# A change to a kernel

A Trainium2 kernel in raw Bass. Each change is traced through the code before it is run; then its result is given, and at the end why.

## The inputs

From the reference program:

~~~python
kernel_name = 'mk_macaron_d2_jaxref_r8_38a9f0'
~~~

The reference program's inputs, by name, type and shape:

~~~text
L0_attn_x: float32 [4, 512, 128]
L0_attn_w_attn: float32 [256, 128]
L0_attn_b_attn: float32 [256]
L0_attn_w_k2: float32 [128, 128]
L0_attn_b_k2: float32 [128]
L0_attn_w_proj: float32 [128, 128]
L0_attn_b_proj: float32 [128]
L0_ffn_W1: float32 [512, 128]
L0_ffn_b1: float32 [512]
L0_ffn_W2: float32 [128, 512]
L0_ffn_b2: float32 [128]
L1_attn_W_attn: float32 [128, 384]
L1_attn_b_attn: float32 [384]
L1_attn_W_proj: float32 [128, 128]
L1_attn_b_proj: float32 [128]
L1_ffn_Wr: float32 [128, 8]
L1_ffn_W1: float32 [8, 128, 512]
L1_ffn_W2: float32 [8, 512, 128]
~~~

## The kernel

This version passes the check below. Parts that the changes do not touch are left out, as marked.

~~~python
from contextlib import ExitStack
import numpy as np
import concourse.bass as bass
from concourse import mybir
F32 = mybir.dt.float32
F32R = mybir.dt.float32r
BF16 = mybir.dt.bfloat16
I32 = mybir.dt.int32
ALU = mybir.AluOpType
ACT = mybir.ActivationFunctionType
AX = mybir.AxisListType
P = 128
D = 128
B, T = 4, 512
NT = T // P
H, HD = 16, 8
HL = 4
NS = H // HL
VW = 32
FF = 512
NF = FF // P
E, CAP = 8, B * T // 8
LG = 256
FE = 512
NG = CAP // P
NTOK = B * T
LN_EPS = 1e-5
DEN_EPS = 1e-6
SCALE = 1.0 / np.sqrt(HD)
# ... lines 30 to 35 stand in the diff
    p = np.arange(P)[:, None]
    f = np.arange(P)[None, :]
    parts = {
        "ident": (p == f),
        "key_before": (p < f),
        "key_upto": (p <= f),
        "add_q": np.where(f > p, MASKED, 0.0),
        "add_k": np.where(p > f, MASKED, 0.0),
        "same_head": (p // HD == f // HD),
        "same_head_v": (p // HD == np.arange(H * VW)[None, :] // VW),
        "ones": np.ones((P, P)),
# ... lines 47 to 52 stand in the diff
    for name, a in parts.items():
        CONST_COLS[name] = (col, col + a.shape[1])
        col += a.shape[1]
    return np.concatenate([np.asarray(a, np.float32) for a in parts.values()], axis=1)
CONSTS = constants()
SEMS = """held loaded experts_loaded first_loaded xt_low w_abs w_sum w_scale w_half w_low
w_tern zeroed pad_zero stats moments var_eps rstd normed xt_mm xt_ready x2_mm x2_ready ffn_h ffn_act
ffn_out ffn_base ffn_x x_in0 x_in1 x_in2 x_in3 qkv_mm proj_evac split_hi split_lo q_kept k_kept xset0 xset1 mset0 mset1 v_kept v_in ma_q ma_k
ma_hi ma_lo mq_kept mk_kept state_in ka_t_mm ka_tok v_aug smax_mm smax_red max_t
max_t_evac st_mm exp_done pv_mm y_evac y_t rcp y_norm err err_pad ma_mm ma_masked
# ... lines 63 to 70 stand in the diff
EXP_PAIRS = [(kt, qt) for kt in range(NT) for qt in range(kt, NT)]
DIAGONAL = [EXP_PAIRS.index((t, t)) for t in range(NT)]
# ... lines 73 to 75 left out
def build(nc, x_in, bias_cols, w_attn_t, w_k2_t, w_proj_t, b_proj, w1_t, w2_t, b2,
          l1_w, l1_bv, l1_wp, l1_bp, wr, mw1, mw2, consts, out):
    ctx = ExitStack()
    with ctx:
        def sb(name, shape, dt=F32):
            return ctx.enter_context(nc.sbuf_tensor("sb_" + name, shape, dt))
        def psum(name, shape):
# ... lines 83 to 89 stand in the diff
        accum = [psum(f"accum{i}", [P, 512]) for i in range(2)]
        turn = [psum(f"turn{i}", [P, 512]) for i in range(2)]
        max_banks = [turn[1], accum[1]]
        cst = sb("cst", [P, CONSTS.shape[1]])
        def const(name):
            a, b = CONST_COLS[name]
            return cst[:, a:b]
        ident = const("ident")
# ... lines 98 to 115 left out
        values_of = [sb(f"values_{i}", [P, NT, D]) for i in range(2)]
# ... lines 117 to 120 left out
        with nc.sbuf_tensor("sb_xsets", [P, 2, T], F32R) as x_sets:
            pass
        with nc.sbuf_tensor("sb_v_high", [P, 2, T], F32) as v_high:
# ... lines 124 to 127 left out
        mv = [sb(f"mv_{i}", [P, NT, 2]) for i in range(2)]
        ve = [sb(f"ve_{i}", [P, NT]) for i in range(2)]
        rstd = [sb(f"rstd_{i}", [P, NT]) for i in range(2)]
        qf = sb("qf", [P, T])
        kf = sb("kf", [P, T])
        yT = w1
        qs = sb("qs", [P, 2, T], F32R)
        ks = sb("ks", [P, 2, T], F32R)
        kaf = sb("kaf", [P, T])
        with nc.sbuf_tensor("sb_qa_pad", [P, H, T], F32R) as qa_pad:
# ... lines 138 to 150 stand in the diff
            pass
        banks = sb("work", [P, NPAIR, 512])
        work = banks[:, 0:8].rearrange("p (n a) c -> p n a c", a=2)
        tmp = banks[:, 8]
        spare_bank = banks[:, 9]
        hidden_acts = [h_act, h_too]
        qfs, kfs = feat[:, 0], feat[:, 1]
        y_ar = sb("y_ar", [P, NT, D])
        y_tmp = [sb(f"y_tmp{i}", [P, T]) for i in range(2)]
        def tokens(a):
# ... lines 161 to 167 stand in the diff
        mneg = sb("mneg", [P, NT, H])
        mT = qs[0:H, 0]
        rcp = sb("rcp", [P, NT * H])
        r8 = [sb(f"r8_{i}", [P, NT, E]) for i in range(6)]
        r1 = [sb(f"r1_{i}", [P, NT]) for i in range(9)]
        onehot_bf = sb("onehot_bf", [P, NT, E], BF16)
# ... lines 174 to 193 stand in the diff
        k_scr = dram("k_scr", [B, H, 4, HD, T])
# ... lines 195 to 202 stand in the diff
            return scr.rearrange("b h c d t -> (b h) c d t")[:, 3]
        def head_rows(scr, b, h, n):
            return scr[b, h].rearrange("c d t -> (c d) t")[0:n]
        def set_rows(scr, b, hs):
            return scr[b, HL * hs:HL * hs + HL].rearrange("h c d t -> (h c d) t")
# ... lines 208 to 211 left out
        def bc(ap, n):
            return ap.unsqueeze(1).broadcast_to([P, n, ap.shape[1]])
        def norm_first(b):
            return b + B * (b // B)
        def norm_second(b):
            return b + B * (b // B) + B
        def norm_of_entry(b):
            return 4 * B + b
        def norm_of_exit(b):
            return 5 * B + b
# ... lines 222 to 225 left out
        def hold(eng, sem, value):
            eng.wait_ge(sem, value)
            eng.sem_inc(s["held"], 1)
        block = ctx.enter_context(nc.Block())
        @block.sync
        def _(sp):
            sp.dma_start(x[0][:], tile_rows(x_in, 0)).then_inc(x_loaded[0], 16)
# ... lines 233 to 240 left out
            for n, (dst, src) in enumerate(loads):
                if n == FIRST_LOADS:
                    sp.dma_start(x[1][:], tile_rows(x_in, 1)).then_inc(x_loaded[1], 16)
                sp.dma_start(dst, src).then_inc(s["loaded"] if n >= FIRST_LOADS else s["first_loaded"], 16)
            for b in range(2, B):
                sp.dma_start(x[b][:], tile_rows(x_in, b)).then_inc(x_loaded[b], 16)
            sp.wait_ge(s["zeroed"], 1)
            zero = e_pad[:].rearrange("p t h v -> p (t h v)")
            by_set = last_rows(k_scr).rearrange("(s h) d t -> s h d t", h=HL)
            for dst in (last_rows(q_scr), last_rows(mk_scr), last_rows(k_scr)[:, 1:HD]):
# ... lines 251 to 260 stand in the diff
                for c, part in enumerate(order):
                    sp.dma_start(scr[:, c], hi_lo[:, part, :].bitcast(F32)).then_inc(kept, 16)
            def load_exp_set(b, hs):
                i, done = hs % 2, s[f"xset{hs % 2}"]
                for hl in range(HL):
                    sp.dma_start(ring[VW * hl:VW * hl + 3 * HD, i, hl].bitcast(F32),
                                 head_rows(q_scr, b, HL * hs + hl, 3 * HD)).then_inc(done, 16)
                sp.dma_start(x_sets[:, i].bitcast(F32), set_rows(k_scr, b, hs)).then_inc(done, 16)
            def load_max_set(b, hs):
                i, done = hs % 2, s[f"mset{hs % 2}"]
                for hl in range(HL):
                    sp.dma_start(ring[VW * hl:VW * hl + 3 * HD, 2 + i, hl].bitcast(F32),
                                 head_rows(k_scr, b, HL * hs + hl, 3 * HD)).then_inc(done, 16)
# ... lines 274 to 294 left out
            def max_row(b, hs):
                sp.dma_start(ring[3 * HD:3 * HD + 1, hs % 2].bitcast(F32),
                             mT[HL * hs:HL * hs + HL].bitcast(F32)).then_inc(s[f"xset{hs % 2}"], 16)
            def keep_values(b):
# ... lines 299 to 301 left out
                sp.dma_start(v_scr[b].rearrange("(t p) d -> p t d", p=P), values_of[b % 2][:]).then_inc(s["v_kept"], 16)
            def keep_softmax(b):
                hold(sp, s["split_lo"], 2 * b + 1)
                stack(qs, q_scr[b], s["q_kept"], (0, 1, 0))
                hold(sp, s["split_lo"], 2 * b + 2)
                stack(ks, k_scr[b], s["k_kept"], (0, 0, 1))
            def keep_features(b):
                hold(sp, s["ma_lo"], 2 * b + 1)
# ... lines 310 to 316 stand in the diff
            hold(sp, s["q_kept"], 48)
            hold(sp, s["k_kept"], 48)
# ... lines 319 to 346 left out
            for b in range(B):
# ... lines 348 to 358 left out
                        load_exp_set(b + 1, hs + 2 - NS)
                if b + 1 < B:
# ... lines 361 to 389 stand in the diff
                stack(qs, mq_scr[b], s["l1_qkept"], (0, 1, 0))
                hold(sp, s["l1_klo"], b + 1)
                stack(ks, mk_scr[b], s["l1_kkept"], (0, 0, 1))
            def load_l1(b, half):
                hold(sp, s["l1_qkept"], 48 * b + 48)
                hold(sp, s["l1_kkept"], 48 * b + 48)
# ... lines 396 to 407 left out
            for b in range(B):
                if b + 1 < B:
                    load_l1(b + 1, 0)
                if b + 2 < B:
# ... lines 412 to 424 stand in the diff
            pool.memset(e_pad[:], 0.0).then_inc(s["zeroed"], 1)
            pool.memset(v_next[:], 1.0).then_inc(s["zeroed"], 1)
            pool.memset(carry[:], 0.0).then_inc(s["zeroed"], 1)
            pool.memset(ring[:].bitcast(F32), 0.0).then_inc(s["zeroed"], 1)
            def rsqrt(r, i=0):
                hold(pool, s["moments"], NT * r + NT)
                pool.tensor_scalar(ve[i][:], mv[i][:, :, 1], LN_EPS, None, ALU.add).then_inc(s["var_eps"], 1)
                pool.wait_ge(s["var_eps"], r + 1)
                pool.tensor_tensor(rstd[i][:], ve[i][:], const("minus_half"), ALU.pow).then_inc(s["rstd"], 1)
            def add_bias(r, b, row, done):
                pool.wait_ge(s["normed"], NT * r + NT)
                pool.tensor_tensor(x[b][:], x[b][:], bc(rows[:, row, :], NT), ALU.add).then_inc(done, 1)
# ... lines 437 to 458 stand in the diff
            def low_features(b):
                low(s["ma_lo"], qaf[b][:], qfs, s["ma_hi"], 2 * b + 1)
# ... lines 461 to 468 left out
            def values(b):
                pool.wait_ge(s["pv_mm"], STEPS * b)
                pool.wait_ge(s["v_in"], 16 * b + 16)
                pool.tensor_copy(v_aug[:].rearrange("p t h v -> p (t h) v")[:, :, 0:HD],
                                 values_of[b % 2][:].rearrange("p t (h d) -> p (t h) d", d=HD)).then_inc(s["v_aug"], 1)
            def errors(b, hs):
# ... lines 475 to 477 left out
                value, answer = (a[:].rearrange("p t (s h d) -> p s t h d", s=NS, h=HL)[:, hs] for a in (v_next, y_ar))
# ... lines 479 to 496 left out
            pool.tensor_scalar(cols[:, NF + 5:NF + 6], cols[:, NF + 2:NF + 3], MA_SCALE, None, ALU.mult).then_inc(s["bias_prep"], 1)
            pool.tensor_copy(spare[:], const("spare_slot")).then_inc(s["bias_prep"], 1)
# ... lines 499 to 503 left out
            pool.memset(v_aug[:], 0.0).then_inc(s["zeroed"], 1)
            pool.wait_ge(s["zeroed"], 5)
            pool.memset(v_aug[:, :, :, HD:HD + 1], 1.0).then_inc(s["zeroed"], 1)
# ... lines 507 to 510 left out
            pool.memset(qa_pad[:].bitcast(F32), 0.0).then_inc(s["zeroed"], 1)
            pool.wait_ge(s["zeroed"], 6)
# ... lines 513 to 515 left out
            rsqrt(norm_first(2 * B - 1), (B - 1) % 2)
            add_bias(norm_first(2 * B - 1), B - 1, 0, s["ffn_base"])
# ... lines 518 to 525 stand in the diff
            pool.wait_ge(s["ffn_out"], 2 * B)
            for a in (h_act[:], v_low[:], v_high[:]):
                pool.memset(a, 0.0).then_inc(s["zeroed"], 1)
# ... lines 529 to 546 stand in the diff
            for b in range(B):
                if b + 2 < B:
# ... lines 549 to 572 stand in the diff
                act.wait_ge(s["xt_mm"], f + 1)
# ... lines 574 to 683 left out
            def relu_experts(m):
                def rows_in(n):
                    act.wait_ge(s["xg_t"], n + 1)
                    if n >= 2:
                        act.wait_ge(s["h_mm"], n - 1)
                    act.copy(y_tmp[n % 2][:, 0:CAP], turn[n % 2][:, 0:CAP]).then_inc(s["xg_evac"], 1)
# ... lines 690 to 756 left out
                attend(b)
            answers_turned(B - 1)
            turned_exit(B - 1)
            router_exp(2 * B - 1)
            act.wait_ge(s["scattered"], 16 * NT * 2 * B)
            relu_experts(1)
        @block.vector
        def _(dve):
            def moments(r, src, i=0):
                for t in range(NT):
                    dve.bn_stats(stats[i][:, t, :], src[:, t, :]).then_inc(s["stats"], 1)
                hold(dve, s["stats"], NT * r + NT)
                for t in range(NT):
                    dve.bn_aggr(mv[i][:, t, :], stats[i][:, t, :]).then_inc(s["moments"], 1)
# ... lines 771 to 777 stand in the diff
                normalise(r, src, dst, r % 2)
            def low(f):
                dve.wait_ge(s["xt_ready"], f + 1)
# ... lines 781 to 790 stand in the diff
                lg = bank[:, LG:LG + NT * E].rearrange("p (t e) -> p t e", e=E)
# ... lines 792 to 794 left out
                dve.tensor_tensor(r8[0][:], lg, r1[0][:].unsqueeze(2).broadcast_to([P, NT, E]), ALU.subtract).then_inc(s["lg_sub"], 1)
                dve.wait_ge(s["lg_sub"], r + 1)
                dve.scalar_tensor_tensor(out=r8[2][:].rearrange("p t e -> p (t e)"), in0=r8[0][:].rearrange("p t e -> p (t e)"),
                                         scalar=0.0, in1=const("down"), op0=ALU.is_ge, op1=ALU.mult).then_inc(s["top_cand"], 1)
# ... lines 799 to 804 left out
            def place(r, b, bank, places):
                dve.wait_ge(s["lg_exp"], r + 1)
                dve.tensor_reduce(r1[2][:], r8[1][:], AX.X, ALU.add).then_inc(s["top_sum"], 1)
# ... lines 808 to 812 left out
                dve.tensor_tensor(r8[4][:], rk, bc(carry[:], NT), ALU.add).then_inc(s["rank_a"], 1)
                dve.wait_ge(s["rank_a"], r + 1)
                dve.tensor_tensor(carry[:], carry[:], total, ALU.add).then_inc(s["rank_b"], 1)
                dve.tensor_tensor(r8[4][:], r8[4][:], r8[3][:], ALU.mult).then_inc(s["rank_c"], 1)
                dve.tensor_tensor(r8[5][:].rearrange("p t e -> p (t e)"), r8[3][:].rearrange("p t e -> p (t e)"),
                                  const("slot_base"), ALU.mult).then_inc(s["rank_c"], 1)
                dve.wait_ge(s["rank_c"], 2 * r + 2)
                dve.tensor_reduce(r1[4][:], r8[4][:], AX.X, ALU.add).then_inc(s["rank_d"], 1)
                dve.tensor_reduce(r1[5][:], r8[5][:], AX.X, ALU.add).then_inc(s["rank_d"], 1)
                dve.wait_ge(s["rank_d"], 2 * r + 2)
                dve.tensor_scalar(r1[6][:], r1[4][:], float(CAP), None, ALU.is_lt).then_inc(s["rank_e"], 1)
# ... lines 824 to 832 stand in the diff
                dve.tensor_tensor(places, r1[7][:], spare[:], ALU.add).then_inc(s["rank_j"], 1)
                dve.tensor_scalar(spare[:], spare[:], float(T), None, ALU.add).then_inc(s["rank_b"], 1)
# ... lines 835 to 839 left out
            def query_features(b):
                dve.scalar_tensor_tensor(out=qaf[b][:], in0=qf[:], scalar=0.02, in1=qf[:],
                                         op0=ALU.mult, op1=ALU.min).then_inc(s["ma_q"], 1)
# ... lines 843 to 855 left out
            def before_attention(b):
# ... lines 857 to 863 stand in the diff
                if b >= 2:
                    dve.wait_ge(s["v_kept"], 16 * b - 16)
                normalise(n, x[b], values_of[b % 2], n % 2)
# ... lines 867 to 888 left out
            def attention(b):
# ... lines 890 to 907 left out
                for n in range(2 * NT):
# ... lines 909 to 911 left out
                    dve.tensor_tensor(work[:, n % 4].rearrange("p a (h q) -> p (a h) q", h=HL),
                                      pair[n % 2][:].rearrange("p a (h q) -> p (a h) q", h=HL),
                                      bc(const("key_before"), 2 * HL), ALU.mult).then_inc(s["ma_masked"], 1)
                    if n % 2 == 1 and n // 2 < NT - 1:
                        dve.wait_ge(s["kv_mm"], (NT - 1) * b + n // 2 + 1)
                        dve.tensor_tensor(kv[:, n // 2, :], turn[0][:, 0:D], const("same_head"), ALU.mult).then_inc(s["kv_evac"], 1)
                dve.wait_ge(s["ym_mm"], NT * b + NT)
                dve.wait_ge(s["yar_evac"], b + 1)
                dve.scalar_tensor_tensor(out=yT[:], in0=accum[0][:], scalar=SCALE, in1=y_tmp[0][:],
                                         op0=ALU.mult, op1=ALU.add).then_inc(s["y_sum"], 1)
# ... lines 922 to 924 left out
                dve.wait_ge(s["attn_base"], b + 1)
# ... lines 926 to 933 stand in the diff
                    low(B + b + 2)
                if b:
                    place(b - 1, b - 1, accum[1], slot_all[:, NT * (b - 1):NT * b])
            dve.wait_ge(x_loaded[0], 16)
# ... lines 938 to 940 left out
            for i, w in enumerate((w1[:], w2_flat)):
                dve.tensor_reduce(wst[:, i:i + 1], w, AX.X, ALU.add, apply_absolute_value=True).then_inc(s["w_abs"], 1)
            normalise(0, x[0], xn_first[0])
            dve.wait_ge(s["w_sum"], 1)
            dve.tensor_scalar(wst[:, 2:4], turn[1][:, 0:2], 1.0 / (FF * D), 1e-8, ALU.mult, ALU.max).then_inc(s["w_scale"], 1)
            dve.wait_ge(s["w_scale"], 1)
            dve.tensor_scalar(wst[:, 4:6], wst[:, 2:4], 0.5, None, ALU.mult).then_inc(s["w_half"], 1)
            dve.tensor_scalar(wst[:, 6:8], wst[:, 2:4], -0.5, None, ALU.mult).then_inc(s["w_half"], 1)
# ... lines 949 to 956 left out
            dve.wait_ge(x_loaded[1], 16)
            norm(1, x[1], xn_first[1])
            for dst, name in ((ident_bf, "ident"), (add_q_bf, "add_q"), (add_k_bf, "add_k"),
                              (before_bf, "key_before"), (ones_bf, "ones")):
                dve.tensor_copy(dst[:], const(name)).then_inc(s["consts_bf"], 1)
            low(1)
# ... lines 963 to 969 stand in the diff
            maxima(0, 12, 16)
# ... lines 971 to 983 left out
            def relu_experts(m):
                for e in range(E):
                    n = E * m + e
                    dve.wait_ge(s["h_mm"], n + 1)
# ... lines 988 to 1002 stand in the diff
            def least(b, i):
                dve.wait_ge(s["l1_z"], 2 * b + i + 1)
                dve.tensor_scalar((tmp, spare_bank)[i], (qf, kf)[i][:], 0.0, None, ALU.min).then_inc(s["l1_min"], 1)
            def feature(b, i):
                dve.wait_ge(s["l1_exp"], 2 * b + i + 1)
                if i:
                    dve.wait_ge(s["l1_kt"], b)
                dve.scalar_tensor_tensor(out=(qaf[b], kaf)[i][:], in0=(qf, kf)[i][:], scalar=0.0, in1=(tmp, spare_bank)[i],
                                         op0=ALU.max, op1=ALU.add).then_inc(s["l1_feat"], 1)
            def split_keys(b):
                dve.wait_ge(s["l1_feat"], 2 * b + 2)
                dve.wait_ge(s["l1_kkept"], 48 * b)
                dve.tensor_copy(ks[:, 0, :], kaf[:]).then_inc(s["l1_khi"], 1)
                dve.wait_ge(s["l1_khi"], b + 1)
                dve.tensor_tensor(ks[:, 1, :], kaf[:], ks[:, 0, :].bitcast(F32), ALU.subtract).then_inc(s["l1_klo"], 1)
            def values(b):
                dve.wait_ge(s["l1_mm"], 3 * b + 3)
# ... lines 1020 to 1024 left out
                    dve.tensor_tensor(half[:, :, :, 0:HD], full[:, 2 * i:2 * i + 2], bias, ALU.add).then_inc(s["l1_vaug"], 1)
            def mask(b, t):
                for pr in range(2):
# ... lines 1028 to 1031 left out
                    dve.tensor_tensor(work[:, n % 4].rearrange("p a (h q) -> p (a h) q", h=HL),
                                      pair[n % 2][:].rearrange("p a (h q) -> p (a h) q", h=HL),
                                      bc(const("key_upto"), 2 * HL), ALU.mult).then_inc(s["l1_masked"], 1)
            def state(b, t):
# ... lines 1036 to 1040 left out
                dve.tensor_tensor(kv1[n % 2].rearrange("p (s c) -> p s c", s=NS), accum[1][:, 0:P].unsqueeze(1).broadcast_to([P, NS, P]),
                                  const("same_head_v").rearrange("p (s c) -> p s c", s=NS), ALU.mult).then_inc(s["l1_kvev"], 1)
            def divide(b, t):
# ... lines 1044 to 1046 left out
                dve.tensor_scalar(rcp[:, 0:H], y[:, :, HD], DEN_EPS, None, ALU.add).then_inc(s["l1_den"], 1)
                dve.wait_ge(s["l1_den"], g + 1)
                dve.reciprocal(rcp[:, H:2 * H], rcp[:, 0:H]).then_inc(s["l1_rcp"], 1)
                dve.wait_ge(s["l1_rcp"], g + 1)
                dve.tensor_tensor(y_ar[:, t, :].rearrange("p (h d) -> p h d", d=HD), y[:, :, 0:HD],
                                  rcp[:, H:2 * H].unsqueeze(2).broadcast_to([P, H, HD]), ALU.mult).then_inc(s["l1_yn"], 1)
# ... lines 1053 to 1064 stand in the diff
                enters = b + 2 < B
                mask(b, 1)
# ... lines 1067 to 1092 left out
                    state(b + 1, 0)
                divide(b, 3)
# ... lines 1095 to 1105 stand in the diff
                for i in range(2):
                    feature(b, i)
                split_keys(b)
# ... lines 1109 to 1115 stand in the diff
            normalise_exit(B - 1)
# ... lines 1117 to 1128 stand in the diff
                return pe.matmul(dst, lhsT, rhs, start=start, stop=stop, skip_group_check=True)
            def tile(a, t):
# ... lines 1131 to 1137 stand in the diff
                turn_tiles(turn[0], src).then_inc(s["xt_mm"], 1)
            def turn_second(f, src):
                pe.wait_ge(s["normed"], NT * norm_second(f) + NT)
                turn_tiles(turn[0], src).then_inc(s["x2_mm"], 1)
# ... lines 1142 to 1155 left out
            def output(f, between=None):
                if f:
                    pe.wait_ge(s["ffn_x"], f)
# ... lines 1159 to 1290 left out
            def attention(b):
# ... lines 1292 to 1323 left out
                for t in range(NT):
                    if t < NT - 1:
                        if t:
                            pe.wait_ge(s["kv_evac"], (NT - 1) * b + t)
                        mm(turn[0][:, 0:D], ka_tok[b][:, t, :], err[:, t, :], start=t == 0, stop=True).then_inc(s["kv_mm"], 1)
# ... lines 1329 to 1333 left out
            def after_attention(b):
                f = B + b
                output(f)
# ... lines 1337 to 1343 stand in the diff
                    logits(b - 1, f - 1, accum[1], xnT[(b - 1) % 2])
                if b + 2 < B:
# ... lines 1346 to 1367 left out
            pe.wait_ge(s["ffn_x"], B)
# ... lines 1369 to 1374 left out
            attention_out(B - 1)
            turn_first(B + 1, xn_third[1])
# ... lines 1377 to 1383 stand in the diff
            ranks(B - 1, accum[1])
            def experts(m):
                def turn_rows(e):
                    n = E * m + e
                    pe.wait_ge(xg_loaded[n % 4], 16 * (n // 4 + 1))
# ... lines 1389 to 1395 stand in the diff
                    pe.wait_ge(s["xg_evac"], n + 1)
                    if n >= 2:
                        pe.wait_ge(s["h_relu_v"], n - 1)
                        pe.wait_ge(s["h_relu_a"], n - 1)
                    for fb in range(NF):
                        last = mm(pair[n % 2][:, fb // 2, (fb % 2) * CAP:(fb % 2 + 1) * CAP],
                                  tile(mw1_sb[:, e, :], fb), y_tmp[n % 2][:, 0:CAP])
                    last.then_inc(s["h_mm"], 1)
                def down(e):
                    n = E * m + e
                    pe.wait_ge(s["h_relu_a"], n + 1)
                    pe.wait_ge(s["h_relu_v"], n + 1)
                    if n >= 2:
                        pe.wait_ge(s["ye_evac"], n - 1)
                    for g in range(NG):
                        for fb in range(NF):
                            last = mm(tile(accum[n % 2], g),
                                      work[:, n % 2, fb // 2, (fb % 2) * CAP + g * P:(fb % 2) * CAP + (g + 1) * P],
                                      mw2_sb[:, e, fb, :], start=fb == 0, stop=fb == NF - 1)
                    last.then_inc(s["ye_mm"], 1)
                turn_rows(0)
                up(0)
                turn_rows(1)
                for e in range(E):
                    if e + 1 < E:
                        up(e + 1)
                    if e + 2 < E:
                        turn_rows(e + 2)
                    down(e)
            pe.wait_ge(s["experts_loaded"], 16 * 2 * E)
            experts(0)
            def turn_norm(r, src):
                pe.wait_ge(s["normed"], NT * r + NT)
                turn_tiles(turn[1], src).then_inc(s["x2_mm"], 1)
# ... lines 1430 to 1442 left out
                    mm(dst[:], tile(l1w, i), xnT[0][:]).then_inc(s["l1_mm"], 1)
# ... lines 1444 to 1512 left out
            def project_out(b):
# ... lines 1514 to 1516 left out
                for t in range(NT):
                    last = mm(tile(turn[1], t), tile(yT, t), l1wp[:])
                last.then_inc(s["l1_out"], 1)
            def turn_exit(b):
# ... lines 1521 to 1527 stand in the diff
                if b:
                    turn_all_answers(b - 1)
# ... lines 1530 to 1535 left out
                if enters:
                    pe.wait_ge(s["l1_x"], b)
# ... lines 1538 to 1614 left out
~~~

## The check

Each version is built for the chip and then run in the instruction-level simulator with its race detector on. The run must end, and the outputs must be finite and agree with the reference within bounds. A version can fail by a data race, a semaphore race, a deadlock, NaN or inf, wrong values, a read of memory that it has not written, or a refusal by the build. The simulator fills memory that was never written with NaN and refuses most reads of bytes that still belong to an earlier tile.

## Change 1, to the kernel above

~~~diff
--- before.py
+++ after.py
@@ -30,6 +30,8 @@
 MA_SCALE = SCALE * 0.02
 NPAIR = NT * (NT + 1) // 2
 MASKED = -1e30
+RW = 2 * D + 2
+ID, GATE, OLD = D, D + 1, D + 2
 LOADS, FIRST_LOADS = 14, 4
 CONST_COLS = {}
 def constants():
@@ -47,6 +49,7 @@
         "minus_half": np.full((P, NT), -0.5),
         "down": np.broadcast_to(np.tile(np.arange(E, 0, -1.0), NT), (P, NT * E)),
         "slot_base": np.broadcast_to(np.tile(CAP * np.arange(E), NT), (P, NT * E)),
+        "spill_ids": np.kron(NTOK + (NTOK // P) * p + np.arange(NTOK // P)[None, :], [[1.0, 0.0]]),
         "spare_slot": NTOK + P * np.arange(NT)[None, :] + p,
     }
     col = 0
@@ -63,8 +66,7 @@
 kv_mm kv_evac ym_mm yar_mm yar_evac y_sum proj_mm attn_base attn_x lg_mm lg_max lg_sub lg_exp
 top_cand top_max top_onehot top_sum rank_mm rank_a rank_b rank_c rank_d rank_e rank_f rank_g
 rank_j scattered xg0 xg1 xg2 xg3 xg_t xg_evac h_mm h_relu_a h_relu_v ye_mm ye_evac
-ye_kept0 ye_kept1 last_gathered0 last_gathered1 last_gathered2 last_gathered3 gathered0 gathered1
-mixed l1_mm l1_z l1_min l1_exp l1_feat l1_hi l1_lo l1_khi l1_klo l1_vaug l1_kt
+ye_kept0 ye_kept1 spill_in places_in kept0 kept1 l1_mm l1_z l1_min l1_exp l1_feat l1_hi l1_lo l1_khi l1_klo l1_vaug l1_kt
 l1_ktok l1_qkept l1_kkept l1_stk0 l1_stk1 l1_s l1_masked l1_kv l1_kvev l1_y l1_yev l1_yt l1_den l1_rcp
 l1_yn l1_y1t l1_y1ev l1_out l1_base l1_x out_done consts_bf bias_prep""".split()
 MAX_PAIRS = [(qt, kt) for qt in range(NT) for kt in range(qt + 1)]
@@ -83,7 +85,7 @@
             return ctx.enter_context(nc.psum_tensor("ps_" + name, shape, F32))
         s = {n: ctx.enter_context(nc.semaphore("s_" + n)) for n in SEMS}
         ye_kept = [s["ye_kept0"], s["ye_kept1"]]
-        last_gathered = [s[f"last_gathered{b}"] for b in range(B)]
+        old_kept = [s["kept0"], s["kept1"]]
         x_loaded = [s[f"x_in{b}"] for b in range(B)]
         xg_loaded = [s["xg0"], s["xg1"], s["xg2"], s["xg3"]]
         pair = [psum(f"pair{i}", [P, 2, 512]) for i in range(2)]
@@ -138,13 +140,20 @@
             pass
         mw1_sb = sb("mw1", [P, E, FE])
         mw2_sb = sb("mw2", [P, E, NF, D])
+        with nc.sbuf_tensor("sb_wide_rows", [P, B, NT, RW], F32) as wide_rows:
+            pass
         ring = sb("ring", [P, NS, HL, T], F32R)
         with nc.sbuf_tensor("sb_v_low", [P, 2, T], F32) as v_low:
             pass
         m_sets = sb("m_sets", [P, 2, T], F32R)
         ka_stk = sb("ka_stk", [P, NS, T], F32R)
         v_aug = sb("v_aug", [P, NT, H, VW])
+        with nc.sbuf_tensor("sb_expert_rows", [P, 4, NG, RW], F32) as xg:
+            pass
+        with nc.sbuf_tensor("sb_exit_rows", [P, 2, NT, RW], F32) as exit_rows:
+            pass
         e_pad = sb("e_pad", [P, NT, H, VW])
+        beyond_e_pad = sb("beyond_e_pad", [P, 8 * RW - NT * H * VW])
         v_next = sb("v_next", [P, NT, D])
         err = v_next
         with nc.sbuf_tensor("sb_h_too", [P, NF, T], F32) as h_too, nc.sbuf_tensor("sb_feat", [P, 2, 2, T], F32R) as feat:
@@ -161,7 +170,8 @@
             return a[:].rearrange("p (t d) -> p t d", d=D)
         xn_first = [tokens(y_tmp[0]), tokens(y_tmp[1]), y_ar, v_next]
         xn_third = [tokens(qf), tokens(kf), tokens(kaf), y_ar]
-        xn_fourth = [tokens(y_tmp[0]), tokens(y_tmp[1]), tokens(yT), v_next]
+        rows_out = [[wide_rows[:, b] for b in range(B)], [exit_rows[:, b % 2] for b in range(B)]]
+        ye = [a[:, CAP:2 * CAP].rearrange("p (g d) -> p g d", d=D) for a in y_tmp]
         kv = sb("kv", [P, NT - 1, D])
         kv1 = [v_next[:].rearrange("p t d -> p (t d)"), w2[:].rearrange("p f d -> p (f d)")]
         mpart = sb("mpart", [P, NS, NPAIR, HL])
@@ -174,20 +184,14 @@
         carry = sb("carry", [P, E])
         spare = sb("spare", [P, NT])
         slot_all = sb("slot_all", [P, NTOK // P], I32)
-        gate_all = sb("gate_all", [P, NTOK // P])
-        xn_in, xn_out = values_of[0], values_of[1]
-        spent = e_pad[:].rearrange("p t h v -> p t (h v)")
-        xg = spent[:, :, 0:NG * D].rearrange("p n (g d) -> p n g d", d=D)
-        ye = spent[:, 0:2, NG * D:2 * NG * D].rearrange("p n (g d) -> p n g d", d=D)
-        def yg_tile(b, t):
-            return spent[:, 2 + t // 2, (NG + t % 2) * D:(NG + t % 2 + 1) * D] if b % 2 else spent[:, t, 0:D]
+        places_back = sb("places_back", [P, 4, NG], I32)
+        xn_in = values_of[0]
         def by_head(a):
             return a.rearrange("p t (h v) -> p t h v", v=VW)
         v_halves = [[v_aug[:, 0:2], v_aug[:, 2:4]], [by_head(h_act[:, 0:2]), by_head(h_act[:, 2:4])],
                     [by_head(v_low[:]), by_head(v_high[:])]]
         def v_tile(b, t):
             return v_halves[b % 3][t // 2][:, t % 2]
-        y_last = banks[:].rearrange("p b c -> p (b c)")[:, 0:B * NT * D].rearrange("p (b t d) -> p b t d", b=B, d=D)
         def dram(name, shape):
             return nc.dram_tensor(name, shape, F32, kind="Internal").ap()
         q_scr = dram("q_scr", [B, H, 4, HD, T])
@@ -195,8 +199,8 @@
         mq_scr = dram("mq_scr", [B, H, 4, HD, T])
         mk_scr = dram("mk_scr", [B, H, 4, HD, T])
         v_scr = dram("v_scr", [B, T, D])
-        xe_scr = dram("xe_scr", [2 * NTOK, D])
-        ye_scr = dram("ye_scr", [2 * NTOK, D])
+        xe_scr = [dram(f"xe_scr{m}", [2 * NTOK, RW]) for m in range(2)]
+        y_scr = [dram(f"y_scr{m}", [2 * NTOK, D]) for m in range(2)]
         def tile_rows(ap, b):
             return ap[bass.ds(b * T, T), :].rearrange("(t p) d -> p t d", p=P)
         def last_rows(scr):
@@ -251,10 +255,6 @@
                 n = dst.shape[0] * dst.shape[1] * dst.shape[2] // P
                 sp.dma_start(dst, zero[:, 0:n]).then_inc(s["pad_zero"], 16)
             sp.dma_start(by_set[:, 1:HL, 0], zero[0:(HL - 1) * B * NS, 0:T]).then_inc(s["pad_zero"], 16)
-            for half in range(2):
-                r0 = half * NTOK // 2
-                for dst in (xe_scr[r0:r0 + NTOK // 2], ye_scr[NTOK + r0:NTOK + r0 + NTOK // 2]):
-                    sp.dma_start(dst.rearrange("(p r) d -> p r d", p=P), zero[:, 0:1024]).then_inc(s["pad_zero"], 16)
             sp.wait_ge(s["zeroed"], 2)
             sp.dma_start(by_set[:, 0, 0], v_next[0:B * NS].rearrange("p t d -> p (t d)")).then_inc(s["pad_zero"], 16)
             def stack(hi_lo, scr, kept, order):
@@ -310,7 +310,7 @@
                 stack(qfs, mq_scr[b], s["mq_kept"], (0, 1, 0))
                 hold(sp, s["ma_lo"], 2 * b + 2)
                 stack(kfs, mk_scr[b], s["mk_kept"], (0, 0, 1))
-            sp.wait_ge(s["pad_zero"], 144)
+            sp.wait_ge(s["pad_zero"], 80)
             keep_values(0)
             keep_values(1)
             keep_softmax(0)
@@ -361,29 +361,41 @@
                     hold(sp, s["max_t_evac"], b + 2)
                     for hs in range(2):
                         max_row(b + 1, hs)
+            for scr in xe_scr:
+                spill = scr[0:NTOK].rearrange("(p r) d -> p r d", p=P)
+                for c, src in ((0, bc(const("ident"), NTOK // P)), (OLD, bc(const("ident"), NTOK // P)),
+                               (ID, const("spill_ids").rearrange("p (r d) -> p r d", d=2))):
+                    sp.dma_start(spill[:, :, c:c + src.shape[2]], src).then_inc(s["spill_in"], 16)
             hold(sp, s["ma_mm"], 2 * NT * B)
             for e in range(E):
                 sp.dma_start(mw1_sb[:, e, :], mw1[e]).then_inc(s["experts_loaded"], 16)
                 sp.dma_start(mw2_sb[:, e], mw2[e].rearrange("(f p) d -> p f d", p=P)).then_inc(s["experts_loaded"], 16)
+            def keep_old(m, b):
+                sp.dma_start(tile_rows(y_scr[m], b), rows_out[m][b][:, :, OLD:RW]).then_inc(old_kept[m], 16)
             def experts(m):
                 sp.wait_ge(s["scattered"], 16 * NT * B * (m + 1))
+                sp.wait_ge(s["spill_in"], 96)
+                hold(sp, old_kept[m], 16 * B)
                 for e in range(4):
                     rows_in(m, e)
-                for e in range(E):
-                    if e + 4 < E:
-                        rows_in(m, e + 4)
-                    answer(m, e)
+                for e in range(4, E):
+                    rows_in(m, e)
+                for kept in ye_kept:
+                    hold(sp, kept, 16 * E * (m + 1))
             def rows_in(m, e):
                 n = E * m + e
                 if n >= 4:
                     sp.wait_ge(s["xg_t"], n - 3)
-                src = xe_scr[e * CAP:(e + 1) * CAP].rearrange("(g p) d -> p g d", p=P)
-                sp.dma_start(xg[:, n % 4], src).then_inc(xg_loaded[n % 4], 16)
-            def answer(m, e):
-                n = E * m + e
-                sp.wait_ge(s["ye_evac"], n + 1)
-                dst = ye_scr[e * CAP:(e + 1) * CAP].rearrange("(g p) d -> p g d", p=P)
-                sp.dma_start(dst, ye[:, n % 2]).then_inc(ye_kept[n % 2], 16)
+                    sp.wait_ge(s["places_in"], n - 3)
+                    sp.wait_ge(s["ye_evac"], n - 3)
+                sp.dma_start(xg[:, n % 4], xe_scr[m][e * CAP:(e + 1) * CAP].rearrange("(g p) d -> p g d", p=P)).then_inc(xg_loaded[n % 4], 16)
+            for b in range(B):
+                hold(sp, s["ffn_x"], B + b + 1)
+                keep_old(0, b)
+            experts(0)
+            for b in range(B):
+                sp.dma_start(x[b][:], tile_rows(y_scr[0], b)).then_inc(x_loaded[b], 16)
+            hold(sp, s["zeroed"], 17)
             experts(0)
             def keep_l1(b):
                 hold(sp, s["l1_lo"], b + 1)
@@ -412,13 +424,15 @@
                     keep_l1(b + 2)
                 if b + 1 < B:
                     load_l1(b + 1, 1)
+                if b:
+                    hold(sp, s["l1_x"], b)
+                    keep_old(1, b - 1)
+            hold(sp, s["l1_x"], B)
+            keep_old(1, B - 1)
             experts(1)
-            for b in range(B):
-                sp.wait_ge(s["mixed"], NT * (B + b + 1))
-                sp.dma_start(tile_rows(out, b), x[b][:]).then_inc(s["out_done"], 16)
-            sp.wait_ge(s["out_done"], 16 * B)
-            for kept in ye_kept:
-                sp.wait_ge(kept, 16 * E)
+            sp.dma_start(out.rearrange("(p r) d -> p (r d)", p=P),
+                         y_scr[1][0:NTOK].rearrange("(p r) d -> p (r d)", p=P)).then_inc(s["out_done"], 16)
+            sp.wait_ge(s["out_done"], 16)
             sp.wait_ge(s["scattered"], 16 * NT * B * 2)
         @block.gpsimd
         def _(pool):
@@ -437,22 +451,32 @@
             def low(n, full, parts, sem, value):
                 pool.wait_ge(sem, value)
                 pool.tensor_tensor(parts[:, 1, :], full, parts[:, 0, :].bitcast(F32), ALU.subtract).then_inc(n, 1)
-            def scatter(r, rows_out, places):
-                hold(pool, s["rank_j"], r + 1)
-                pool.wait_ge(s["pad_zero"], 144)
+            def scatter(m, b):
+                hold(pool, s["rank_j"], B * m + b + 1)
+                if b == 0:
+                    pool.wait_ge(s["pad_zero"], 80)
+                    pool.wait_ge(s["spill_in"], 96)
                 for t in range(NT):
-                    pool.indirect_dma_start(xe_scr, bass.IndirectOffsetOnAxis(ap=places[:, t:t + 1], axis=0),
-                                            rows_out[:, t, :], None).then_inc(s["scattered"], 16)
-            def gather(b):
-                if b == 0:
-                    for kept in ye_kept:
-                        pool.wait_ge(kept, 8 * E)
-                if b >= 2:
-                    hold(pool, s["mixed"], NT * (b - 1))
-                for t in range(NT):
-                    pool.indirect_dma_start(yg_tile(b, t), None, ye_scr,
-                                            bass.IndirectOffsetOnAxis(ap=slot_all[:, NT * b + t:NT * b + t + 1],
-                                                                      axis=0)).then_inc(s[f"gathered{b % 2}"], 16)
+                    i = NT * b + t
+                    pool.indirect_dma_start(xe_scr[m], bass.IndirectOffsetOnAxis(ap=slot_all[:, i:i + 1], axis=0),
+                                            rows_out[m][b][:, t, :], None).then_inc(s["scattered"], 16)
+            def places_of(n):
+                pool.wait_ge(xg_loaded[n % 4], 16 * (n // 4 + 1))
+                if n >= 4:
+                    pool.wait_ge(ye_kept[n % 2], 16 * NG * ((n - 2) // 2))
+                pool.tensor_copy(places_back[:, n % 4, :], xg[:, n % 4, :, ID]).then_inc(s["places_in"], 1)
+            def scatter_back(m):
+                hold(pool, old_kept[m], 16 * B)
+                places_of(E * m)
+                for e in range(E):
+                    n = E * m + e
+                    if e + 1 < E:
+                        places_of(n + 1)
+                    pool.wait_ge(s["places_in"], n + 1)
+                    hold(pool, s["ye_evac"], n + 1)
+                    for g in range(NG):
+                        pool.indirect_dma_start(y_scr[m], bass.IndirectOffsetOnAxis(ap=places_back[:, n % 4, g:g + 1], axis=0),
+                                                ye[n % 2][:, g, :], None).then_inc(ye_kept[n % 2], 16)
             def low_parts(b):
                 low(s["split_lo"], qf[:], qs, s["split_hi"], 2 * b + 1)
                 low(s["split_lo"], kf[:], ks, s["split_hi"], 2 * b + 2)
@@ -518,8 +542,8 @@
             for b in range(B):
                 rsqrt(norm_second(B + b), b % 2)
                 if b:
-                    scatter(b - 1, xn_fourth[b - 1], slot_all[:, NT * (b - 1):NT * b])
-            scatter(B - 1, xn_fourth[B - 1], slot_all[:, NT * (B - 1):NT * B])
+                    scatter(0, b - 1)
+            scatter(0, B - 1)
             pool.wait_ge(s["rank_b"], 2 * B)
             pool.memset(carry[:], 0.0).then_inc(s["zeroed"], 1)
             pool.tensor_copy(spare[:], const("spare_slot")).then_inc(s["zeroed"], 1)
@@ -529,18 +553,19 @@
             pool.wait_ge(s["zeroed"], 12)
             for a in v_halves[1] + v_halves[2]:
                 pool.memset(a[:, :, :, HD:HD + 1], 1.0).then_inc(s["zeroed"], 1)
+            pool.wait_ge(s["scattered"], 16 * NT * B)
+            pool.wait_ge(old_kept[0], 16 * B)
+            pool.memset(wide_rows[:], 0.0).then_inc(s["zeroed"], 1)
+            scatter_back(0)
             def base(b):
                 pool.wait_ge(s["normed"], NT * norm_of_entry(b) + NT)
                 pool.tensor_tensor(x[b][:], x[b][:], bc(rows[:, 3, :], NT), ALU.add).then_inc(s["l1_base"], 1)
             def low_queries(b):
                 low(s["l1_lo"], qaf[b][:], qs, s["l1_hi"], b + 1)
-            gather(0)
             rsqrt(norm_of_entry(0), 0)
-            gather(1)
             base(0)
             low_queries(0)
             rsqrt(norm_of_entry(1), 1)
-            gather(2)
             base(1)
             low_queries(1)
             rsqrt(norm_of_entry(2), 0)
@@ -549,24 +574,15 @@
                     base(b + 2)
                 if b:
                     rsqrt(norm_of_exit(b - 1), (b - 1) % 2)
-                if b + 3 < B:
-                    gather(b + 3)
                 if b + 2 < B:
                     low_queries(b + 2)
                 if b:
-                    scatter(B + b - 1, xn_out, slot_all[:, NT * (b - 1):NT * b])
+                    scatter(1, b - 1)
                 if b + 3 < B:
                     rsqrt(norm_of_entry(b + 3), (b + 3) % 2)
             rsqrt(norm_of_exit(B - 1), (B - 1) % 2)
-            scatter(2 * B - 1, xn_out, slot_all[:, NT * (B - 1):NT * B])
-            for kept in ye_kept:
-                pool.wait_ge(kept, 16 * E)
-            pool.wait_ge(s["ye_mm"], 2 * E)
-            for b in range(B):
-                for t in range(NT):
-                    i = NT * b + t
-                    pool.indirect_dma_start(y_last[:, b, t, :], None, ye_scr,
-                                            bass.IndirectOffsetOnAxis(ap=slot_all[:, i:i + 1], axis=0)).then_inc(last_gathered[b], 16)
+            scatter(1, B - 1)
+            scatter_back(1)
         @block.scalar
         def _(act):
             def turned_high(f):
@@ -771,7 +787,7 @@
             def normalise(r, src, dst, i=0):
                 dve.wait_ge(s["rstd"], r + 1)
                 for t in range(NT):
-                    dve.tensor_scalar(dst[:, t, :], src[:, t, :], mv[i][:, t, 0:1], rstd[i][:, t:t + 1],
+                    dve.tensor_scalar(dst[:, t, 0:D], src[:, t, :], mv[i][:, t, 0:1], rstd[i][:, t:t + 1],
                                       ALU.subtract, ALU.mult).then_inc(s["normed"], 1)
             def norm(r, src, dst):
                 moments(r, src, r % 2)
@@ -781,10 +797,12 @@
                 dve.tensor_tensor(xs[f % 2][:, 1, :], turn[0][:], xs[f % 2][:, 0, :].bitcast(F32), ALU.subtract).then_inc(s["xt_low"], 1)
             def flat(a):
                 return (a if isinstance(a, bass.AP) else a[:]).rearrange("p t d -> p (t d)")
+            def by_token(a):
+                return a[:].rearrange("p (t d) -> p t d", d=D)
             def ffn_x(f, src, dst):
                 dve.wait_ge(s["ffn_out"], f + 1)
                 dve.wait_ge(s["ffn_base"], f + 1)
-                dve.scalar_tensor_tensor(out=flat(dst), in0=accum[0][:], scalar=0.5, in1=flat(src),
+                dve.scalar_tensor_tensor(out=dst, in0=by_token(accum[0]), scalar=0.5, in1=src[:],
                                          op0=ALU.mult, op1=ALU.add).then_inc(s["ffn_x"], 1)
                 dve.wait_ge(s["ffn_x"], f + 1)
             def choose(r, bank):
@@ -824,9 +842,10 @@
                 dve.tensor_tensor(r1[7][:], r1[4][:], r1[5][:], ALU.add).then_inc(s["rank_e"], 1)
                 dve.wait_ge(s["rank_e"], 2 * r + 2)
                 dve.tensor_tensor(r1[7][:], r1[7][:], spare[:], ALU.subtract).then_inc(s["rank_f"], 1)
-                dve.scalar_tensor_tensor(out=gate_all[:, NT * b:NT * (b + 1)],
+                dve.scalar_tensor_tensor(out=rows_out[r // B][b][:, :, GATE],
                                          in0=r1[6][:], scalar=0.5, in1=r1[3][:],
                                          op0=ALU.mult, op1=ALU.mult)
+                dve.tensor_scalar(rows_out[r // B][b][:, :, ID], spare[:], float(-NTOK), None, ALU.add)
                 dve.wait_ge(s["rank_f"], r + 1)
                 dve.tensor_tensor(r1[7][:], r1[7][:], r1[6][:], ALU.mult).then_inc(s["rank_g"], 1)
                 dve.wait_ge(s["rank_g"], r + 1)
@@ -857,7 +876,7 @@
                 n, last = norm_second(b), b == B - 1
                 if last:
                     maxima(0, 0, 4)
-                ffn_x(b, x[b], x[b])
+                ffn_x(b, x[b], x[b][:])
                 moments(n, x[b], n % 2)
                 if last:
                     maxima(0, 4, 6)
@@ -926,8 +945,9 @@
                 dve.tensor_tensor(flat(x[b]), accum[1][:], flat(x[b]), ALU.add).then_inc(s["attn_x"], 1)
                 dve.wait_ge(s["attn_x"], b + 1)
             def after_attention(b):
-                ffn_x(B + b, x[b], x[b])
-                norm(norm_second(B + b), x[b], xn_fourth[b])
+                old = rows_out[0][b][:, :, OLD:RW]
+                ffn_x(B + b, x[b], old)
+                norm(norm_second(B + b), old, rows_out[0][b])
                 if b:
                     choose(b - 1, accum[1])
                 if b + 2 < B:
@@ -963,7 +983,7 @@
             for b in range(2, B):
                 dve.wait_ge(x_loaded[b], 16)
                 if b == 3:
-                    dve.wait_ge(s["pad_zero"], 144)
+                    dve.wait_ge(s["pad_zero"], 80)
                 norm(b, x[b], xn_first[b])
             for b in range(B):
                 before_attention(b)
@@ -988,15 +1008,14 @@
                     dve.tensor_scalar(work[:, n % 2, 1, :], pair[n % 2][:, 1, :], 0.0, None, ALU.max).then_inc(s["h_relu_v"], 1)
                     dve.wait_ge(s["ye_mm"], n + 1)
                     if n >= 2:
-                        dve.wait_ge(ye_kept[n % 2], 16 * (n // 2))
-                    dve.tensor_copy(ye[:, n % 2].rearrange("p g d -> p (g d)"), accum[n % 2][:, 0:NG * D]).then_inc(s["ye_evac"], 1)
-            def combine(b):
-                dve.wait_ge(s[f"gathered{b % 2}"], 16 * NT * (b // 2 + 1))
-                for t in range(NT):
-                    dve.scalar_tensor_tensor(out=x[b][:, t, :], in0=yg_tile(b, t),
-                                             scalar=gate_all[:, NT * b + t:NT * b + t + 1],
-                                             in1=x[b][:, t, :], op0=ALU.mult, op1=ALU.add).then_inc(s["mixed"], 1)
-                dve.wait_ge(s["mixed"], NT * b + NT)
+                        dve.wait_ge(ye_kept[n % 2], 16 * NG * (n // 2))
+                    for g in range(NG):
+                        last = dve.scalar_tensor_tensor(out=ye[n % 2][:, g, :], in0=accum[n % 2][:, g * D:(g + 1) * D],
+                                                        scalar=xg[:, n % 4, g, GATE:GATE + 1], in1=xg[:, n % 4, g, OLD:RW],
+                                                        op0=ALU.mult, op1=ALU.add)
+                    last.then_inc(s["ye_evac"], 1)
+            def entry(b):
+                dve.wait_ge(x_loaded[b], 32)
                 moments(norm_of_entry(b), x[b], b % 2)
             def normalise_entry(b):
                 normalise(norm_of_entry(b), x[b], xn_in, b % 2)
@@ -1053,12 +1072,15 @@
             def leave(b):
                 dve.wait_ge(s["l1_out"], b + 1)
                 dve.wait_ge(s["l1_base"], b + 1)
-                dve.tensor_tensor(flat(x[b]), turn[1][:], flat(x[b]), ALU.add).then_inc(s["l1_x"], 1)
+                if b >= 2:
+                    dve.wait_ge(s["scattered"], 16 * NT * (B + b - 1))
+                    dve.wait_ge(old_kept[1], 16 * (b - 1))
+                old = rows_out[1][b][:, :, OLD:RW]
+                dve.tensor_tensor(old, by_token(turn[1]), x[b][:], ALU.add).then_inc(s["l1_x"], 1)
                 dve.wait_ge(s["l1_x"], b + 1)
-                moments(norm_of_exit(b), x[b], b % 2)
+                moments(norm_of_exit(b), old, b % 2)
             def normalise_exit(b):
-                dve.wait_ge(s["scattered"], 16 * NT * (B + b))
-                normalise(norm_of_exit(b), x[b], xn_out, b % 2)
+                normalise(norm_of_exit(b), rows_out[1][b][:, :, OLD:RW], rows_out[1][b], b % 2)
             def place_exit(b):
                 place(B + b, b, turn[1], slot_all[:, NT * b:NT * (b + 1)])
             def attend(b):
@@ -1095,11 +1117,11 @@
                 if b:
                     place_exit(b - 1)
                 if b + 3 < B:
-                    combine(b + 3)
+                    entry(b + 3)
             relu_experts(0)
             dve.wait_ge(s["zeroed"], 16)
             for b in range(2):
-                combine(b)
+                entry(b)
                 normalise_entry(b)
                 for i in range(2):
                     least(b, i)
@@ -1109,7 +1131,7 @@
                 values(b)
             mask(0, 0)
             state(0, 0)
-            combine(2)
+            entry(2)
             for b in range(B):
                 attend(b)
             leave(B - 1)
@@ -1117,12 +1139,6 @@
             choose(2 * B - 1, turn[1])
             place_exit(B - 1)
             relu_experts(1)
-            for b in range(B):
-                dve.wait_ge(last_gathered[b], 16 * NT)
-                for t in range(NT):
-                    dve.scalar_tensor_tensor(out=x[b][:, t, :], in0=y_last[:, b, t, :],
-                                             scalar=gate_all[:, NT * b + t:NT * b + t + 1],
-                                             in1=x[b][:, t, :], op0=ALU.mult, op1=ALU.add).then_inc(s["mixed"], 1)
         @block.tensor
         def _(pe):
             def mm(dst, lhsT, rhs, start=True, stop=True):
@@ -1131,7 +1147,7 @@
                 return a[:, t * P:(t + 1) * P]
             def turn_tiles(dst, src):
                 for t in range(NT):
-                    last = pe.transpose(tile(dst, t), src[:, t, :], ident)
+                    last = pe.transpose(tile(dst, t), src[:, t, 0:D], ident)
                 return last
             def turn_first(f, src):
                 pe.wait_ge(s["normed"], NT * norm_first(f) + NT)
@@ -1337,7 +1353,7 @@
                 if b + 1 < B:
                     hidden(f + 1)
                 if b:
-                    turn_second(f - 1, xn_fourth[b - 1])
+                    turn_second(f - 1, rows_out[0][b - 1])
                     if b >= 2:
                         pe.wait_ge(s["lg_sub"], b - 1)
                         pe.wait_ge(s["rank_c"], 2 * b - 2)
@@ -1377,7 +1393,7 @@
             pe.wait_ge(s["attn_x"], B)
             for b in range(B):
                 after_attention(b)
-            turn_second(2 * B - 1, xn_fourth[B - 1])
+            turn_second(2 * B - 1, rows_out[0][B - 1])
             pe.wait_ge(s["lg_sub"], B - 1)
             pe.wait_ge(s["rank_c"], 2 * B - 2)
             logits(B - 1, 2 * B - 1, accum[1], xnT[(B - 1) % 2])
@@ -1389,7 +1405,7 @@
                     if n >= 2:
                         pe.wait_ge(s["xg_evac"], n - 1)
                     for g in range(NG):
-                        last = pe.transpose(tile(turn[n % 2], g), xg[:, n % 4, g, :], ident)
+                        last = pe.transpose(tile(turn[n % 2], g), xg[:, n % 4, g, 0:D], ident)
                     last.then_inc(s["xg_t"], 1)
                 def up(e):
                     n = E * m + e
@@ -1521,7 +1537,7 @@
                 pe.wait_ge(s["l1_x"], b + 1)
                 if b + 3 < B:
                     pe.wait_ge(s["l1_z"], 2 * (b + 3) + 2)
-                turn_norm(norm_of_exit(b), xn_out)
+                turn_norm(norm_of_exit(b), rows_out[1][b])
             def attend(b):
                 enters = b + 2 < B
                 scores(b, 1)
~~~

### Trace

1. The diff, hunk by hunk.
- Constants: `RW = 258`, `ID = 128`, `GATE = 129`, `OLD = 130`, and a 32-column `spill_ids`.
- SEMS: the gather and mix semaphores go; `spill_in`, `places_in`, `kept0`, `kept1` come in.
- Buffers: `wide_rows` is scoped ahead of `ring`; `xg` and `exit_rows` are scoped ahead of `e_pad` plus `beyond_e_pad`. `ye` moves to the upper halves of `y_tmp`, and `places_back` is new.
- DRAM: `xe_scr[m]` has 258-wide rows, and `y_scr[m]` is new.
- SP: the `pad_zero` total becomes 80. There are spill loads, `keep_old`, a new `experts`/`rows_in`, x reloads, and one store of `out`.
- Pool: `scatter(m, b)`, `places_of`, `scatter_back`, and a memset of `wide_rows`.
- DVE: strided normalise and ffn_x outputs, GATE/ID columns, a gated evacuation, `entry` in place of `combine`, and `leave` into `exit_rows`.
- PE: sources are cut to `0:D`.

2. Are the overlays large enough? `wide_rows` holds 4*4*258 = 4128 words, and `ring` holds 4*4*512 = 8192. `xg` holds 4*2*258 = 2064, and `exit_rows` 2*4*258 = 2064. `e_pad` has 2048 and `beyond_e_pad` 2064-2048 = 16. They fit exactly. Growth is small (128 + 64 + 32 bytes, less 64 for `gate_all`), and the total cannot be formed from the printed lines.

3. `pad_zero`: three `last_rows` DMAs, one `by_set[:, 1:HL, 0]` and one from `v_next` make 5*16 = 80. The waits agree. `spill_in`: 2 scratches * 3 DMAs * 16 = 96, and together they cover columns 0..257 of rows 0..2047, so an unfilled expert slot is finite.

4. Are destination rows of the back scatter unique? A spill row has id 2048+16p+r, which lies in 2048..4095 of `y_scr`. A token row has `spare - NTOK` = 512b+128t+p, in 0..2047. Overflowed tokens are covered by `keep_old`. Uniqueness within one indirect DMA holds.

5. Back-scatter counts. Per expert there are NG = 2 DMAs, 32 increments on `ye_kept[n % 2]`. After 8 experts each parity has 4*32 = 128 = `16 * E * 1`. DVE waits `16 * NG * (n // 2)`: n=2 needs 32, n=7 needs 96. `places_of(4)` needs 16*2*1 = 32, which is expert 0's pair, so slot 0 of `places_back` is free.

6. Gated evacuation operands: in0 is PSUM `accum`, the scalar and in1 are SBUF `xg`, and the output is SBUF. One PSUM tensor input is legal. Before it, `ye_mm` follows the transpose of that `xg` slot, which waited for `xg_loaded`. Reuse of a slot waits `xg_t`, `places_in` and `ye_evac` at n-3, which names expert n-4.

7. `zeroed`: Pool waits 12, then does four memsets of ones (16), then `wide_rows` (17). SP's `hold(sp, s["zeroed"], 17)` can be met. Pool reaches `scatter_back(0)` after it, so SP's hold on `ye_kept` is not circular.

8. SP's main sequence after `rows_in` reads: four `keep_old(0, b)`, `experts(0)`, four x reloads, `hold(sp, s["zeroed"], 17)`, then the old context line `experts(0)` again, then `def keep_l1`. Is the second call real? The hunk header says 41 new lines. Counting context and plus lines gives 38 up to the `zeroed` hold, then `experts(0)`, `def keep_l1(b):` and `hold(sp, s["l1_lo"], b + 1)`: 41. The call stands twice.

9. First call by hand. n=0..3 issue with no slot wait. n=4 waits `xg_t` 1, `places_in` 1, `ye_evac` 1, so the load of slot 0 for n=0 has landed and been read. At the end each of `xg0..xg3` is 32, `xg_t` = 8, `places_in` = 8, `ye_evac` = 8, and both `ye_kept` are 128.

10. Second call by hand. `scattered` 256, `spill_in` 96 and `old_kept[0]` 64 are all met already. `rows_in(0, 0)` has n=0 and waits for nothing; it writes `xg[:, 0]` and adds 16 to `xg0`. Likewise n=1..3. `rows_in(0, 4)` has n=4 and waits `xg_t` >= 1, `places_in` >= 1, `ye_evac` >= 1, all stale at 8. It writes `xg[:, 0]` again. Does anything order the two writes? No wait on `xg0` stands between them, and the remaining shield is the queue. The Trainium skill's page "DMA: Bandwidth & Descriptors" says a later descriptor's completion does not show that an earlier one has finished writing, and that only the completion semaphore orders two DMAs. So the two writes of `xg[:, 0]` are unordered, on every schedule, and the same holds for slots 1, 2 and 3.

11. Could the final hold of the call cover it? `hold(sp, kept, 16 * E)` is met at once from the first call and says nothing of these loads.

12. Consequences further on. `leave(0)` writes `exit_rows[:, 0]`, the bytes of `xg` slots 0 and 1, and for b<2 waits only `l1_out` and `l1_base`. No wait there names the duplicated loads. Each `xg` semaphore ends at 64, while for n=8 `places_of` and `turn_rows` wait 16*3 = 48. They pass before `rows_in(1, 0)` has landed; they could read exit rows or expert 0's rows. The waits for 48 stand much later.

13. Remaining places. GATE and ID columns are written without an increment, but `rank_j` follows on the same DVE queue before `scatter`. `leave(2)` waits `scattered` 16*4*5 and `old_kept[1]` 16, which covers exit row 0 in its slot. The `out` store follows `ye_kept` 256 on both. These close.

14. Weighing. The overlay sizes and the operands of the gated evacuation hold. The leftover `experts(0)` reloads four slots twice with stale waits, and the first thing met is two DMA writes to `xg[:, 0]` with nothing between them. The early pass of `xg0` >= 48 and wrong values come later in the run. The forecast is a data race on the expert-row buffer.

Verdict before the run: it fails with a data race (chance of passing: 4 in 100).

### Result

The version failed with a data race.

~~~text
RaceCondition: Single-core race (core 0)
WRITE(sb_expert_rows) without proper synchronization with prior op WRITE(sb_expert_rows) that updates s_xg0 to 48, but this WRITE only waited on s_xg0 >= 32. Both are SDMA packets (numbered per (queue, engine) ring, over the whole run, in the order their producers registered them): prior is packets on HWDGE queue of SP (qSPDynamicHW) engines 0,1,2,3,4,5,6,7,8,9,10,11,12,13,14,15 (#321 on engine 0); current is packets on HWDGE queue of SP (qSPDynamicHW) engines 0,1,2,3,4,5,6,7,8,9,10,11,12,13,14,15 (#325 on engine 0): same ring (engine 0), but no packet from #321 up to (not including) #325 carr [cut]
Prior Instruction I-559 :  SP DMACopy out=[dt.float32@sb_expert_rows_set:[[2064, 128], [258, 2], [1, 258]]] in=[dt.float32@xe_scr0_set:[[258, 128], [33024, 2], [1, 258]]] queue=qSPDynamicHW mode=Copy oob_is_err=True cce_op=AluOpType.bypass single_packet=False ant_dge_precooked=True  update:S[s_xg0]+=16
Current Instruction I-566 :  SP DMACopy wait:S[s_ye_evac]>=1 out=[dt.float32@sb_expert_rows_set:[[2064, 128], [258, 2], [1, 258]]] in=[dt.float32@xe_scr0_set+264192:[[258, 128], [33024, 2], [1, 258]]] queue=qSPDynamicHW mode=Copy oob_is_err=True cce_op=AluOpType.bypass single_packet=False ant_dge_precooked=True  update:S[s_xg0]+=16
~~~

## Why change 1 failed

Another version passed the same check. Against the failing version (the hunks that bear on the fault; 6 others are left out):

~~~diff
--- before.py
+++ after.py
@@ -85,7 +85,8 @@
             return ctx.enter_context(nc.psum_tensor("ps_" + name, shape, F32))
         s = {n: ctx.enter_context(nc.semaphore("s_" + n)) for n in SEMS}
         ye_kept = [s["ye_kept0"], s["ye_kept1"]]
-        old_kept = [s["kept0"], s["kept1"]]
+        old_kept = [[s["kept0"]] * 2, [s["kept1"], s["kept2"]]]
+        sent = [[s["scattered"]] * 2, [s["left1"], s["left2"]]]
         x_loaded = [s[f"x_in{b}"] for b in range(B)]
         xg_loaded = [s["xg0"], s["xg1"], s["xg2"], s["xg3"]]
         pair = [psum(f"pair{i}", [P, 2, 512]) for i in range(2)]
@@ -395,8 +397,7 @@
             experts(0)
             for b in range(B):
                 sp.dma_start(x[b][:], tile_rows(y_scr[0], b)).then_inc(x_loaded[b], 16)
-            hold(sp, s["zeroed"], 17)
-            experts(0)
+            hold(sp, s["zeroed"], 18)
             def keep_l1(b):
                 hold(sp, s["l1_lo"], b + 1)
                 stack(qs, mq_scr[b], s["l1_qkept"], (0, 1, 0))
@@ -1073,8 +1076,8 @@
                 dve.wait_ge(s["l1_out"], b + 1)
                 dve.wait_ge(s["l1_base"], b + 1)
                 if b >= 2:
-                    dve.wait_ge(s["scattered"], 16 * NT * (B + b - 1))
-                    dve.wait_ge(old_kept[1], 16 * (b - 1))
+                    dve.wait_ge(sent[1][b % 2], 16 * NT * (b // 2))
+                    dve.wait_ge(old_kept[1][b % 2], 16 * (b // 2))
                 old = rows_out[1][b][:, :, OLD:RW]
                 dve.tensor_tensor(old, by_token(turn[1]), x[b][:], ALU.add).then_inc(s["l1_x"], 1)
                 dve.wait_ge(s["l1_x"], b + 1)
~~~

SP calls `experts(0)` twice: the change added a call after the `keep_old(0, b)` loop, and the old one survives after `hold(sp, s["zeroed"], 17)`. The first call leaves `xg0` at 32, and `xg_t`, `places_in` and `ye_evac` at 8. In the second, `rows_in(0, 0)` (I-559, source offset 0) raises `xg0` to 48. `rows_in(0, 4)` (I-566, offset 4*256*258 = 264192) writes the same slot after waits for 1, all stale. The known count is therefore only 32, as the message says.

The deciding rule comes from the Trainium skill's DMA page: DMAs on the same queue are not ordered in their writes, and only the completion semaphore orders them. The message agrees.

The passing version deletes the second call, which is a cure. `rows_in` is unchanged there; in a single call its waits at `n - 3` name real readers of the load being replaced.

A chip would likely be harmed too (not run). The duplicates bring each `xg` semaphore to 64, so `places_of(8)`, which needs 48, passes before layer 1's load. After issuing its last scatter Pool waits only on `old_kept[1]` before it (the `ye_kept` wait of `places_of(8)`, for 96, is already met), while SP must first see `scattered` at 512. Pool can then take stale row ids.

The trace in hindsight. The forecast was right; step 10 decided it, after step 8 proved by the hunk's 41 lines that both calls stand. Step 13 is false: "leave(2) waits `scattered` 16*4*5 and `old_kept[1]` 16, which covers exit row 0". Batch 1's scatters raise the same semaphore, so 320 can likely be met by a mixture while batch 0's scatters still read (not run). The passing version lacks this second fault: it has `sent[1][b % 2]` and `old_kept[1][b % 2]`. Step 12's further fault, the early 48, is not in the passing version either, since the second call is gone. The result settles step 10 only.

To carry over. When a diff moves or adds a call to a helper with absolute semaphore thresholds, look among the context lines for the old call: a second run meets every wait with stale counts. Where buffers alternate, check also whether the DMAs of both slots raise one semaphore.
